# A change to a kernel

A Trainium2 kernel in raw Bass for eight cores. Each change is traced through the code before it is run; then its result is given, and at the end why.

## The kernel

This version passes the check below. Parts that the changes do not touch are left out, as marked.

~~~python
import contextlib
import math
import numpy as np
import ml_dtypes
import concourse.bass as bass
import concourse.mybir as mybir
from concourse.bass_utils import run_bass_kernel_spmd
F32 = mybir.dt.float32
BF16 = mybir.dt.bfloat16
I32 = mybir.dt.int32
I16 = mybir.dt.int16
AF = mybir.ActivationFunctionType
ALU = mybir.AluOpType
NCORE = 8
S = 8192
# ... lines 16 to 23 left out
NTC = 8
# ... lines 25 to 27 left out
NPAIR = NIC // 2
NU = 2 * NPAIR
SUBS = ((0, 11), (11, 21), (21, 32), (32, 43))
KC = (11, 10, 11, 11)
NPC = (21, 22)
NV = 14
NW = 4 * NV
SLOT = ((3, 4, 5, 6, 7, 8, 9, 10, 0, 1, 2, 3, 4, 5, 0, 1, 6, 7, 8, 9, 10),
# ... lines 36 to 58 left out
    [(8, 512, 512), (9, 512, 512), (10, 768, 256), (11, 768, 256)],
]
VW = 130
XORD = [2, 3, 4, 5, 6, 7, 8, 9, 0, 1, 10, 11]
NXS = 4
NXO = 8
NYT = 2
NFK = 28
H_Q = 4
H_O = H_Q + 2 * NH
H_G = H_O + 8 * NHS
H_D = H_G + 4 * NIC
PTOFF = []
_c = 0
for _grp in SGROUPS:
    for _kc, _q0, _n in _grp:
        PTOFF.append((_c, _q0))
        _c += _n
XCD = {(n, jb): k + 1 for k, (n, jb) in enumerate(
    [(n, 0) for n in range(7)] + [(8, 0), (9, 0), (10, 0), (11, 0), (11, 2)])}
XCA = {(n, jb): k + 1 for k, (n, jb) in enumerate(
    [(n, jb) for n in range(12) for jb in range(4) if (n, jb) not in XCD])}
def nrm_at(n, half):
    return 1 + half if n == 0 else 13 + half if n == 11 else n + 2
def rope_q(h, p):
    return (1, 2, 5, 6)[p] if h == 0 else 8 + 4 * (h - 1) + p
ROPE_K = (0, 3, 4, 7)
def o_half(hs, q):
    return 15 * hs + q + 1
def o_bank(hs, tc):
    return 15 * hs + 8 + tc
SLOT_AT, PRIOR = {}, {}
_n = [0] * 11
for _c in range(2):
    _last = {}
    for _j, _s in enumerate(SLOT[_c]):
        _n[_s] += 16
# ... lines 96 to 105 stand in the diff
        return nc.dram_tensor(name, shape, dt, kind="ExternalInput").ap()
    t_xs = din("xs", [12, 128, D], F32)
    t_xt = din("xt", [NJ // 2, 128, 2 * TOWN], F32)
    t_wk = din("wkt", [128, D], F32)
    t_wv = din("wvt", [128, D], F32)
    t_wq = din("wqt", [NH, 128, D], F32)
    t_wo = din("wot", [NHS, 128, NJ * 512], F32)
    t_gq = din("gqt", [NIC, 128, D], I32)
    t_uq = din("uqt", [NIC, 128, D], I32)
    t_dc = din("dct", [NPAIR, 128, 1024], I32)
    t_du = din("dut", [4, NV, 128, 5632], I32)
    t_su = din("sut", [NPAIR, 128, 512], F32)
    t_sdc = din("sdc", [2, 128, 1024], F32)
    t_sdu = din("sdu", [2, NV, 128, 512], F32)
    t_c1 = din("c1", [128, 2 * TOWN + 32], BF16)
    t_c2 = din("c2", [128, 2 * 512 + 24], BF16)
    t_ident = din("ident", [128, 128], BF16)
    t_y = nc.dram_tensor("y", [NJ // 2, 128, 2 * TOWN], F32,
                         kind="ExternalOutput").ap()
    t_xa = nc.dram_tensor("xa", [NJ // 2, 128, 2 * TOWN], F32,
                          kind="Internal").ap()
    t_ysp = nc.dram_tensor("ysp", [4, 128, NPAIR * 512], BF16,
                           kind="Internal").ap()
    BASE = 16512
    A_WR = BASE
    A_XNT = A_WR + 32768
    A_R1 = A_XNT + 65536
    A_R2 = A_R1 + 65536
    def sb(name, shape, dt, off):
        return nc.alloc_sbuf_tensor_at(name, shape, dt, offset=off)
    ring = sb("wr", [128, 8 * 2048], BF16, A_WR)
    wr = [ring[:, 2048 * i:2048 * (i + 1)] for i in range(8)]
    xnt = sb("xnt", [128, NJ * TOWN], BF16, A_XNT)
    xst = [sb(f"xst{i}", [128, D], F32, A_R1 + 16384 * i)
           for i in range(NXS)]
    xnb = [sb(f"xnb{i}", [128, D], BF16, A_R1 + 16384 * i)
# ... lines 142 to 169 left out
    assert o <= 229344
# ... lines 171 to 185 left out
    assert p <= A_PT + 24576
# ... lines 187 to 191 left out
    assert A_W1 + 4096 <= A_QR and A_QR + 4096 + 8192 <= A_PT
    A_SUM = A_PT + 12288
    w67 = [sb(f"w67_{i}", [128, 4096], BF16, a)
           for i, a in enumerate((A_SUM, A_QR + 4096))]
    w1 = [sb(f"w1_{i}", [128, 2048], BF16, a)
          for i, a in enumerate((A_SUM + 8192, A_W1))]
    sg = sb("sg", [128, 2 * TOWN], F32, A_PT)
    yt = [sb(f"yt{i}", [128, 2 * TOWN], BF16, a)
          for i, a in enumerate((A_PT + 8192, A_QR))]
    snap = sb("snap", [128, 1536], F32, A_R1 + 51200)
    cc = sb("cc", [128, 2 * TOWN], F32, A_R1 + 51200 + 6144)
    dring = sb("dr", [128, 11264], BF16, A_WR + 10240)
    sdc = sb("sdc_sb", [128, 1024], F32, A_WR)
# ... lines 205 to 211 left out
    xd = [sb(f"xd{i}", [128, 512], F32,
             A_XNT + 171776 + 2048 * i if i < 4 else
             A_WR + 4096 + 2048 * (i - 4) if i < 7 else A_DW + 5632)
          for i in range(NTC)]
    fy = [{m: sb(f"fy{i}_{m}", [128, 5632], BF16, A_XNT + a)
           for m, a in at_off.items()}
          for i, at_off in enumerate((
# ... lines 219 to 223 left out
    with st:
        ps = st.enter_context(nc.psum_tensor("ps", [128, 4096], F32))
        def bank(i):
            return ps[:, i * 512:(i + 1) * 512]
        def bankbf(i):
            return bank(i).bitcast(BF16)
# ... lines 230 to 243 left out
        xd_io = [sem(f"xd_io{i}") for i in range(NTC)]
        sdc_in, dcc_io = sem("sdc_in"), sem("dcc_io")
        c_made, c_scaled, c_added = sem("c_made"), sem("c_scaled"), sem("c_added")
        dm_made, dprepped, d_formed = sem("dm_made"), sem("dprepped"), sem("d_formed")
# ... lines 248 to 250 left out
        o_made, gu_made = sem("o_made"), sem("gu_made")
# ... lines 252 to 259 left out
        formed, prepped = sem("formed"), sem("prepped")
# ... lines 261 to 269 left out
        for u in range(NU):
# ... lines 271 to 300 left out
        BANK = {5: 0, 2: 1, 4: 2, 3: 3, 1: 4, 7: 5, 6: 6}
        BLOCK = ((2, 0), (1, 3))
        RAW = ((3, 6), (7, 4))
# ... lines 304 to 313 left out
        def gu_at(u, m):
            return 7 * u + ORDER.index(m) + 1
        def y_spilled(p):
            return 16 * (p // NYT + 1)
        def dm_at(w, m):
            return 7 * w + ORDER.index(m) + 1
        def d_operand(w, m):
# ... lines 321 to 327 left out
            return dring[:, o:o + n]
# ... lines 329 to 332 left out
        def gpsimd_program(g):
# ... lines 334 to 357 left out
                hs, q = (i - 8 - H_O) // 8, (i - 8 - H_O) % 8
                g.wait_ge(o_made, o_half(hs, q) if q < 7 else o_bank(hs, 7))
                load(i)
            for u in range(2, NU):
                g.wait_ge(gu_made, gu_at(u - 2, 3))
                load(H_G + 4 * u + 2)
                load(H_G + 4 * u + 3)
                g.wait_ge(gu_made, gu_at(u - 2, 4))
                load(H_G + 4 * u)
                load(H_G + 4 * u + 1)
            def load_pair(c, j):
                k = SLOT[c][j]
                g.dma_start(
                    dring[:, 1024 * k:1024 * k + 1024].bitcast(I16),
                    t_dc[21 * c + j]).then_inc(cw_in[k], 16)
            def load_blocks(w, n):
                c = 256 * KC[w // 28 * 2 + w % 2]
                o = w % 2 * 5632 + n * c
                g.dma_start(
                    dring[:, o:o + c].bitcast(I16),
                    t_du[w // 28 * 2 + w % 2][w // 2 % NV][
                        :, n * c:n * c + c]).then_inc(dw_in[w % 2 * 2 + n], 16)
            for c in range(2):
                for j in range(NPC[c]):
                    if PRIOR[c, j] is not None:
                        g.wait_ge(c_made, c_pair(c, PRIOR[c, j]))
                    elif c == 0:
                        g.wait_ge(gu_made, gu_at(NU - 2, 4) if j < 8
                                  else gu_at(NU - 1, 3))
                    else:
                        w = 26 if SLOT[c][j] < 5 else 27
                        g.wait_ge(dm_made, dm_at(w, 4))
                        g.wait_ge(dprepped, 5 * w + 5)
                    load_pair(c, j)
                for w in range(28 * c, 28 * c + 28):
                    if w == 28 * c:
# ... lines 394 to 400 stand in the diff
                        g.wait_ge(dprepped, 5 * (w - 2) + 5)
                        load_blocks(w, 1)
                        g.wait_ge(dm_made, dm_at(w - 2, 4))
                    load_blocks(w, 0)
        def sync_program(y):
            for c in range(2):
                y.dma_start(
                    xst[0][:, c * 2048:(c + 1) * 2048],
                    t_xs[XORD[0]][:, c * 2048:(c + 1) * 2048]
                ).then_inc(x_in[0] if c else x_in_a, 16)
            for n in range(1, 12):
                if n >= NXS:
                    y.wait_ge(turned, 4 * (n - NXS) + 4)
                y.dma_start(xst[n % NXS][:, :], t_xs[XORD[n]]
                            ).then_inc(x_in[n % NXS], 16)
            def turn(h, b):
                c = h * TOWN + b * 256
                y.wait_ge(blended, 6 * (4 * h + b) + 6)
                y.dma_start_transpose(
                    at[:, c:c + 256].rearrange("p (q t) -> p q t", t=128),
                    ac[b % 2][:, :]).then_inc(at_in[b], 16)
            for i in range(4 * (NH - 1)):
                turn(i // 4, i % 4)
                if i == 4 * (NH - 1) - 2:
                    y.wait_ge(av_made, 4 * (NH - 2) + 4)
                    y.wait_ge(scored, 4 * (NH - 1) + 4)
                    for tc in range(NTC):
                        y.dma_start(xo[tc][:, :], out_at(t_xt, 0, tc)
                                    ).then_inc(xo_io[tc], 16)
            for b in range(4):
                turn(NH - 1, b)
            y.wait_ge(av_made, 4 * NH)
            y.wait_ge(sigmoided, 4 * NH)
            for b in range(4):
                y.wait_ge(at_in[b], 16 * NH)
            y.wait_ge(o_made, o_bank(0, 7))
            for p in range(2):
                y.dma_start(su[p][:, :], t_su[p]).then_inc(su_in[p], 16)
            for tc in range(NTC):
                y.wait_ge(o_added, 8 * (NHS - 1) + tc + 1)
                y.dma_start(out_at(t_xa, NHS - 1, tc),
                            xo[tc][:, :]).then_inc(xo_io[tc], 16)
            def spill(p):
                y.wait_ge(y_made, p + 1)
                y.dma_start(
                    t_ysp[:, :, p * 512:p * 512 + 512].rearrange(
# ... lines 447 to 455 stand in the diff
                    ).then_inc(y_in[i][g], 16)
            for p in range(NPAIR):
                if p + 2 < NPAIR:
                    y.wait_ge(prepped, 5 * (2 * p + 1) + 2)
                    y.dma_start(su[p % 2][:, :], t_su[p + 2]
                                ).then_inc(su_in[p % 2], 16)
                if p:
                    spill(p - 1)
# ... lines 464 to 483 stand in the diff
                y.dma_start(sdu[n % 2][:, :], t_sdu[n // NV][n % NV]
                            ).then_inc(sdu_in[n % 2], 16)
            for n in range(2 * NV):
                c = n // NV
                if n % NV == 0:
                    y.wait_ge(c_scaled, 21 + 22 * c)
                    unit_scales(n)
                    unit_scales(n + 1)
                    for tc in range(4):
                        y.wait_ge(xd_io[tc], 32 * c + 32)
                else:
                    y.wait_ge(dcc_io, 32 * n)
                y.dma_start(dcc[:, :], t_xa[2 + n % NV]).then_inc(dcc_io, 16)
                y.wait_ge(dprepped, 5 * (2 * n + 1) + 2)
                if n % NV + 2 < NV:
                    unit_scales(n + 2)
# ... lines 500 to 516 stand in the diff
            y.wait_ge(dcc_io, 64 * NV)
            for tc in range(NTC):
                y.wait_ge(xd_io[tc], 64)
        def tensor_program(t):
            def wait_copy(n, jb):
                if (n, jb) in XCD:
                    t.wait_ge(copied_v, XCD[(n, jb)])
                else:
                    t.wait_ge(copied_a, XCA[(n, jb)])
            def wait_tile(n):
                for jb in range(4):
                    wait_copy(n, jb)
            def wait_w(i):
                t.wait_ge(w_in[i % 8], w_at(i))
            def turn(n):
                for jb in range(4):
                    b = (5, 6, 7, 4)[jb]
                    if jb % 2 == 0:
                        t.wait_ge(normed, nrm_at(n, jb // 2)
                                  if n in (0, 11) else nrm_at(n, 0))
                    if n == 0 and jb == 0:
                        t.wait_ge(ident_in, 16)
                    if n:
                        wait_copy(n - 1, jb)
                    for k in range(8):
                        j = jb * 8 + k
                        ins = t.transpose(
                            bankbf(b)[:, k * 128:(k + 1) * 128],
                            xnb[n % NXS][:, j * 128:(j + 1) * 128],
                            ident[:, :])
                    ins.then_inc(turned, 1)
            def v_part(n, b=3):
                c0 = n % 4 % (4 if n < 8 else 2) * 128
                wait_tile(n)
                if n == 0:
                    wait_w(2)
                    wait_w(3)
                if n in (4, 8):
                    t.wait_ge(v_copied, n // 4)
                for j in range(NJ):
                    ins = t.matmul(
                        bank(b)[:, c0:c0 + 128],
# ... lines 559 to 561 left out
                ins.then_inc(v_made, 1)
# ... lines 563 to 567 left out
            def k_half(x, n, half, b=2):
                for j in range(half * 16, half * 16 + 16):
                    ins = t.matmul(
                        bank(b)[:, 0:n],
# ... lines 572 to 574 left out
                if half == 1:
                    ins.then_inc(k_made, 1)
            def q_part(h, g):
# ... lines 578 to 583 left out
                for k in range(16):
                    j = half * 16 + k
                    ins = t.matmul(
                        bank(ts)[:, :], wr[i % 8][:, k * 128:(k + 1) * 128],
                        own(ts)(j),
                        start=(j == 0), stop=(j == NJ - 1))
                ins.then_inc(q_made, 1)
            def scores(h, g):
                if h == 0:
                    t.wait_ge(roped, (10, 12, 14, 16)[g])
                elif g < 3:
# ... lines 595 to 601 left out
                for kc, q0, n in SGROUPS[g]:
                    d0 = 0
                    while d0 < n:
                        m = min(n - d0, 512 - (col + d0) % 512)
                        ins = t.matmul(
# ... lines 607 to 612 left out
                ins.then_inc(scored, 1)
            def av(h, b):
# ... lines 615 to 622 left out
                for qi in range(2):
                    qc = 2 * b + qi
                    for part in range(3):
                        for k2 in range(2):
                            kc = 2 * (b + part) + k2
                            off, q0 = PTOFF[kc]
                            ins = t.matmul(
# ... lines 630 to 635 left out
                ins.then_inc(av_made, 1)
# ... lines 637 to 642 left out
            def o_fill(tc, k0, k1):
                for k in range(k0, k1):
                    i = H_O + k // 4
                    t.matmul(
                        bank(tc), w_tile(i, k, tc), at_half(k, tc),
# ... lines 648 to 729 left out
            def pass_half(i, ks, nk, rhs, tcs, inc_at):
                for tc in tcs:
                    for k in ks:
                        ins = t.matmul(
                            bank(tc), w_tile(i, k, tc), rhs(k, tc),
                            start=(k == 0), stop=(k == nk - 1))
                    if tc in inc_at:
                        ins.then_inc(o_made, 1)
            every = range(NTC)
            t.wait_ge(blended, 24 * NH)
            for q in range(7):
                pass_half(H_O + q, range(4 * q, 4 * q + 4), NJ, at_half,
                          range(5, NTC), (7,))
            wait_heads(NH)
            pass_half(H_O + 7, (NH - 1,), NJ, at_half, range(5), every)
            pass_half(H_O + 7, range(28, 32), NJ, at_half, range(5, NTC),
                      every)
            for hs in range(1, NHS):
                for q in range(8):
# ... lines 749 to 751 left out
                    if q == 0:
                        for tc in every:
                            t.wait_ge(o_added, 8 * (hs - 1) + tc + 1)
                            pass_half(i, ks, NJ, at_half, (tc,), (7,))
                    else:
                        pass_half(i, ks, NJ, at_half, every,
                                  every if q == 7 else (7,))
            for u in range(NU):
                for m in ORDER:
                    if u == 0:
                        t.wait_ge(o_added, 8 * (NHS - 1) + BANK[m] + 1)
                    elif m == 5:
                        t.wait_ge(snapped, 3 * u - 2)
                    elif m == 2:
                        t.wait_ge(snapped, 3 * u)
                    elif m == 3:
                        t.wait_ge(joined, 4 * u - 2)
                    elif m == 1:
                        t.wait_ge(joined, 4 * u - 1)
                    elif m == 6:
                        t.wait_ge(joined, 4 * u)
                    if m == 5:
                        t.wait_ge(prepped, 5 * u + 1)
                        if u == 0:
                            t.wait_ge(formed, 4)
                    elif m == 7 and u == 0:
                        t.wait_ge(formed, 5)
                    elif m == 2:
                        t.wait_ge(prepped, 5 * u + 2)
                    elif m == 3:
                        t.wait_ge(prepped, 5 * u + 5)
                    w, x = operand(u, m), FORM[m]
                    for k in range(16):
                        ins = t.matmul(
                            bank(BANK[m]),
                            w[:, k * 128:(k + 1) * 128],
                            x[:, k * 512:(k + 1) * 512],
# ... lines 789 to 809 stand in the diff
                    if j == 0:
                        if c == 0:
                            t.wait_ge(snapped, 3 * NU)
                            t.wait_ge(joined, 4 * NU - 2)
# ... lines 814 to 838 stand in the diff
                            t.wait_ge(dsnapped, 3 * n)
                        elif i == 0 and m == 3:
                            t.wait_ge(djoined, 6 * n - 4)
                        elif i == 0 and m == 1:
                            t.wait_ge(djoined, 6 * n - 1)
                        elif i == 0 and m == 6:
                            t.wait_ge(djoined, 6 * n)
                        if m == 5:
                            t.wait_ge(dprepped, 5 * w + 1)
                            if n % NV == 0:
                                t.wait_ge(d_formed, 10 * c + (5, 8)[i])
                        elif m == 2:
                            t.wait_ge(dprepped, 5 * w + 2)
                        elif m == 3:
                            t.wait_ge(dprepped, 5 * w + 4)
                        elif m == 1:
                            t.wait_ge(dprepped, 5 * w + 5)
                        elif m == 6 and n % NV == 0:
                            t.wait_ge(d_formed, 10 * c + (5, 10)[i])
                        wt = d_operand(w, m)
                        for k in range(kc):
                            ins = t.matmul(
                                bank(BANK[m]), wt[:, k * 128:k * 128 + 128],
                                fy[i][m][:, k * 512:k * 512 + 512],
                                start=(i == 0 and k == 0),
                                stop=(i == 1 and k == kc - 1))
                        ins.then_inc(dm_made, 1)
        def vector_program(v):
            def bn_piece(n, c):
                if n == 0 and c == 0:
                    v.wait_ge(x_in_a, 16)
                elif c == (4 if n == 0 else 0):
                    v.wait_ge(x_in[n % NXS], x_at(n))
                ins = v.bn_stats(bst[n % 2][:, c * 6:(c + 1) * 6],
                                 xst[n % NXS][:, c * 512:(c + 1) * 512])
                if c == 7:
                    ins.then_inc(piece_stat, 1)
# ... lines 876 to 900 left out
            def rope_b(r, dst, src, sin):
# ... lines 902 to 905 left out
                v.tensor_tensor(dst, rt1[:, 0:n], rt2[:, 0:n], ALU.add
                                ).then_inc(roped, 1)
            def k_rope_a(m):
# ... lines 909 to 916 left out
                rope_a(ROPE_K[m], bank(b)[:, 0:n], cos[:, c0:c0 + n],
                       sin[:, c0:c0 + n])
            def k_rope_b(m):
# ... lines 920 to 923 left out
                rope_b(ROPE_K[m], krt[:, kcol:kcol + n], bank(b)[:, 0:n],
                       sin[:, c0:c0 + n])
            def q_rope_a(h, p):
# ... lines 927 to 931 left out
                rope_a(rope_q(h, p),
                       bank(p // 2)[:, p % 2 * 256:p % 2 * 256 + 256],
                       cosq[:, c:c + 256], sinq[:, c:c + 256])
            def q_rope_b(h, p):
                c = p * 256
                rope_b(rope_q(h, p), qr[h % 3][:, c:c + 256],
                       bank(p // 2)[:, p % 2 * 256:p % 2 * 256 + 256],
# ... lines 939 to 990 left out
            for i in range(4 * NH):
# ... lines 992 to 998 left out
                v.tensor_reduce(pairs(dd[p2]), sums, mybir.AxisListType.X,
                                ALU.add).then_inc(blended, 1)
# ... lines 1001 to 1007 left out
                v.tensor_reduce(w12[p2][:, :], pairs(ww[p2]),
                                mybir.AxisListType.X, ALU.add
# ... lines 1010 to 1014 left out
                for qi in range(2):
                    ins = v.scalar_tensor_tensor(
                        ct[qi][:, :], part(qi, 1), w12[p2][:, qi:qi + 1],
                        ct[qi][:, :], ALU.mult, ALU.add)
                ins.then_inc(blended, 1)
# ... lines 1020 to 1022 left out
                for qi in range(2):
                    ins = v.scalar_tensor_tensor(
                        ac[p2][:, qi * 128:(qi + 1) * 128], part(qi, 2),
                        ww[p2][:, 2 * qi + 1:2 * qi + 2], ct[qi][:, :],
                        ALU.mult, ALU.add)
                ins.then_inc(blended, 1)
# ... lines 1029 to 1034 left out
            def times_scale(w, s):
                m, c = w.shape[-1], s.shape[-1]
                return v.scalar_tensor_tensor(
# ... lines 1038 to 1040 left out
                    ALU.add, ALU.mult)
            def scale_tiles(u):
# ... lines 1043 to 1045 left out
                for half in (2, 3, 0, 1):
                    i = H_G + 4 * u + half
                    v.wait_ge(w_in[i % 8], w_at(i))
                    if half == 3:
                        times_scale(ring[:, s + 4096:s + 8192],
                                    scales[:, c + 128:c + 256]
                                    ).then_inc(prepped, 1)
                    if half == 1:
                        times_scale(ring[:, s:s + 4096],
                                    scales[:, c:c + 128]
                                    ).then_inc(prepped, 1)
            def sum_tiles(u):
                s = unit(u) * 2048
                if u >= 2:
                    v.wait_ge(gu_made, 7 * (u - 2) + 7)
                v.wait_ge(prepped, 5 * u + 2)
                v.tensor_tensor(w67[u % 2][:, :], ring[:, s:s + 4096],
                                ring[:, s + 4096:s + 8192], ALU.add
                                ).then_inc(prepped, 1)
                v.tensor_tensor(w1[u % 2][:, :], ring[:, s:s + 2048],
                                ring[:, s + 6144:s + 8192], ALU.add
                                ).then_inc(prepped, 1)
# ... lines 1068 to 1071 left out
                v.wait_ge(prepped, 5 * u + 3)
                v.tensor_tensor(inner, inner, outer, ALU.subtract
                                ).then_inc(prepped, 1)
            mid, ends = cc[:, 0:TOWN], cc[:, TOWN:2 * TOWN]
            def join_mid(u):
                v.wait_ge(snapped, 3 * u + 3)
                v.wait_ge(gu_made, max(gu_at(u, 3), gu_at(u, 4)))
                if u % 2:
                    v.wait_ge(siluted, u // 2 + 1)
                elif u:
                    v.wait_ge(y_made, u // 2)
                v.tensor_tensor(mid, ps[:, 1024:2048], snap[:, 0:1024],
                                ALU.add).then_inc(joined, 1)
                v.tensor_tensor(ends, ps[:, 1024:2048], snap[:, 512:1536],
                                ALU.subtract).then_inc(joined, 1)
            def join_ends(u):
                p = u // 2
                two = ends.rearrange("p (a c) -> p a c", c=512)
                v.wait_ge(gu_made, gu_at(u, 1))
                v.wait_ge(joined, 4 * u + 2)
                v.tensor_tensor(
                    two, bank(BANK[1]).unsqueeze(1).broadcast_to(
                        [128, 2, 512]), two, ALU.add).then_inc(joined, 1)
                v.wait_ge(gu_made, 7 * u + 7)
                v.wait_ge(joined, 4 * u + 3)
                v.tensor_tensor(ends, ps[:, 2560:3584], ends, ALU.add
# ... lines 1098 to 1104 left out
            def add_out(hs):
                for tc in range(NTC):
                    v.wait_ge(xo_io[tc], 32 * hs + 16)
                    v.wait_ge(o_made, o_bank(hs, tc))
                    v.tensor_tensor(xo[tc][:, :], bank(tc), xo[tc][:, :],
                                    ALU.add).then_inc(o_added, 1)
            def scale_pair(c, j):
                k = SLOT[c][j]
                v.wait_ge(cw_in[k], SLOT_AT[c, j])
                v.wait_ge(sdc_in, 16 * c + 16)
                o = 512 if 21 * c + j == NPAIR - 1 else 0
                times_scale(dring[:, 1024 * k:1024 * k + 1024],
                            sdc[:, o:o + 512]).then_inc(c_scaled, 1)
            def form_y(c, i, m, x, y, op):
                n = KC[2 * c + i] * 512
                v.tensor_tensor(fy[i][m][:, 0:n], fy[i][x][:, 0:n],
                                fy[i][y][:, 0:n], op).then_inc(d_formed, 1)
            def scale_blocks(w):
                c, n, kc = w // 28, w // 2, KC[w // 28 * 2 + w % 2]
                v.wait_ge(sdu_in[n % 2], 16 * (n // 2 + 1))
                for half in (1, 0):
# ... lines 1126 to 1128 left out
                    if c == 0 or w % 2 == 0:
                        ins = times_scale(dring[:, o:o + kc * 256], scales)
                    else:
                        tail = sdu[n % 2][:, 256 + half * 128:384 + half * 128]
                        for a in (o, o + kc * 128):
                            times_scale(dring[:, a:a + 1280], scales)
                            ins = times_scale(dring[:, a + 1280:a + 1408],
                                              tail)
                    ins.then_inc(dprepped, 1)
            def sum_blocks(w):
                kc = KC[w // 28 * 2 + w % 2]
                o, z = w % 2 * 5632, kc * 128
                if w >= 2:
                    v.wait_ge(dm_made, 7 * (w - 1))
                if w % 28 == 1:
                    v.wait_ge(xd_io[7], 32 * (w // 28) + 32)
                v.wait_ge(dprepped, 5 * w + 2)
                v.tensor_tensor(dw67[w % 2][:, 0:2 * z],
                                dring[:, o:o + 2 * z],
                                dring[:, o + 2 * z:o + 4 * z], ALU.add
                                ).then_inc(dprepped, 1)
                inner = dring[:, o + z:o + 3 * z].rearrange(
                    "p (a c) -> p a c", c=z)
                outer = dring[:, o:o + 4 * z].rearrange(
                    "p (a c) -> p a c", c=z)[:, 0:4:3, :]
                v.wait_ge(dprepped, 5 * w + 3)
                v.tensor_tensor(inner, inner, outer, ALU.subtract
                                ).then_inc(dprepped, 1)
                if w:
                    v.wait_ge(dm_made, dm_at(w - 1, 1))
                v.tensor_tensor(dw1[:, 0:z], dring[:, o:o + z],
                                dring[:, o + 3 * z:o + 4 * z], ALU.add
                                ).then_inc(dprepped, 1)
            d_mid, d_ends = dcc[:, 0:TOWN], dcc[:, TOWN:2 * TOWN]
            def unit_mid(n):
                v.wait_ge(dcc_io, 32 * n + 16)
                v.wait_ge(dm_made, max(dm_at(2 * n + 1, 3),
                                       dm_at(2 * n + 1, 4)))
                v.tensor_tensor(d_mid, ps[:, 1024:2048], d_mid, ALU.add
                                ).then_inc(djoined, 1)
                v.tensor_tensor(d_ends, ps[:, 1024:2048], d_ends, ALU.add
                                ).then_inc(djoined, 1)
                v.wait_ge(dsnapped, 3 * n + 3)
                v.wait_ge(djoined, 6 * n + 1)
                v.tensor_tensor(d_mid, d_mid, dsnap[:, 0:1024], ALU.add
                                ).then_inc(djoined, 1)
                v.wait_ge(djoined, 6 * n + 2)
                v.tensor_tensor(d_ends, d_ends, dsnap[:, 512:1536],
                                ALU.subtract).then_inc(djoined, 1)
            def unit_ends(n):
                two = d_ends.rearrange("p (a c) -> p a c", c=512)
                v.wait_ge(dm_made, dm_at(2 * n + 1, 1))
                v.wait_ge(djoined, 6 * n + 4)
                v.tensor_tensor(
                    two, bank(BANK[1]).unsqueeze(1).broadcast_to(
                        [128, 2, 512]), two, ALU.add).then_inc(djoined, 1)
                v.wait_ge(dm_made, 7 * (2 * n + 2))
# ... lines 1186 to 1191 stand in the diff
                    if j == 10:
                        for g in range(2):
                            v.wait_ge(y_in[0][g], 64 * (c + 1))
                        if c == 0:
                            v.wait_ge(gu_made, 7 * NU)
                            v.wait_ge(y_made, NPAIR)
                        else:
                            v.wait_ge(dm_made, 7 * (28 - 1))
                        form_y(c, 0, 1, 3, 4, ALU.add)
                    elif j == 11:
                        form_y(c, 0, 2, 6, 4, ALU.add)
                    elif j == 12:
                        form_y(c, 0, 5, 3, 7, ALU.add)
                    elif j == 18:
                        v.wait_ge(c_made, c_pair(c, 10))
                        v.wait_ge(d_formed, 10 * c + 3)
                        form_y(c, 0, 7, 7, 4, ALU.subtract)
                        form_y(c, 0, 6, 6, 3, ALU.subtract)
                for g in range(2):
                    v.wait_ge(y_in[1][g], 64 * (c + 1))
                if c == 0:
                    for p in (NPAIR - 2, NPAIR - 1):
                        v.wait_ge(y_out[p % NYT], y_spilled(p))
                else:
                    v.wait_ge(dm_made, 7 * 28)
# ... lines 1217 to 1229 stand in the diff
            a11, a21, a12, a22 = (x_block(i) for i in range(4))
            for hs in range(NHS):
                if hs == NHS - 1:
                    form(1, a11, a22, ALU.add, 1)
                    form(2, a21, a22, ALU.add, 3)
                    form(6, a21, a11, ALU.subtract)
                    scale_tiles(0)
                    form(5, a11, a12, ALU.add, 5)
                add_out(hs)
            sum_tiles(0)
            v.wait_ge(formed, 4)
            form(7, a12, a22, ALU.subtract)
            for u in range(NU):
# ... lines 1243 to 1251 stand in the diff
            for c in range(2):
                first_columns(c, 4)
                for w in range(28 * c, 28 * c + 28):
                    if w % 28 < 27:
                        scale_blocks(w + 1)
                    elif c == 0:
                        for j in range(4):
                            scale_pair(1, j)
                    if w % 2:
                        unit_mid(w // 2)
                    if w % 28 < 27:
                        sum_blocks(w + 1)
                    if w % 2:
                        unit_ends(w // 2)
        def scalar_program(s):
            s.dma_start(ident[:, :], t_ident).then_inc(ident_in, 16)
            def root(n):
                p = n % 2
                s.wait_ge(stat, n + 1)
                s.activation(sd[p][:, :], mv[p][:, 1:2], AF.Sqrt,
                             bias=epst[:, :], scale=1.0).then_inc(rooted, 1)
            def normal(n):
                w = D // 2 if n in (0, 11) else D
                s.wait_ge(shift, n + 1)
                for c in range(0, D, w):
                    if c:
                        s.wait_ge(normed, nrm_at(n, 0))
                    s.activation(
                        xnb[n % NXS][:, c:c + w], xst[n % NXS][:, c:c + w],
                        AF.Identity, bias=nmr[n % 2][:, :],
                        scale=rstd[n % 2][:, :]).then_inc(normed, 1)
            def x_copy(n, *jbs):
                for jb in jbs:
                    b = (5, 6, 7, 4)[jb]
                    s.wait_ge(turned, 4 * n + jb + 1)
                    s.activation(
# ... lines 1288 to 1290 left out
            def v_copy(last_n, n, kc, b=3):
                s.wait_ge(v_made, last_n + 1)
                s.activation(
                    vaug[:, :].rearrange("p (k n) -> p k n", n=VW)[
                        :, kc:kc + n, 0:128],
                    bank(b)[:, 0:n * 128].rearrange("p (k n) -> p k n", n=128),
# ... lines 1297 to 1334 left out
            for i in range(4 * NH):
# ... lines 1336 to 1339 left out
                for qi in range(2):
                    ins = s.activation(
# ... lines 1342 to 1344 left out
                ins.then_inc(weighed, 1)
            def store(hs):
                for tc in range(NTC):
                    s.wait_ge(o_added, 8 * hs + tc + 1)
                    s.dma_start(out_at(t_xa, hs, tc),
                                xo[tc][:, :]).then_inc(xo_io[tc], 16)
            def load(hs):
                for tc in range(NTC):
                    s.wait_ge(xo_io[tc], 32 * hs)
                    s.dma_start(xo[tc][:, :], out_at(t_xt, hs, tc)
                                ).then_inc(xo_io[tc], 16)
            for hs in range(NHS - 1):
                store(hs)
                load(hs + 1)
            def keep(u, m, *cols):
                s.wait_ge(gu_made, gu_at(u, m))
                for c in cols:
                    s.activation(snap[:, c:c + 512], bank(BANK[m]),
                                 AF.Identity, bias=0.0, scale=1.0
                                 ).then_inc(snapped, 1)
            for u in range(NU):
                p = u // 2
                if u:
                    s.wait_ge(joined, 4 * u - 2)
                keep(u, 5, 512)
                keep(u, 2, 0, 1024)
                if u % 2:
                    if p == 0:
                        for tc in range(NTC):
                            s.wait_ge(xo_io[tc], 32 * NHS)
                    s.wait_ge(joined, 4 * u)
                    if p:
                        s.wait_ge(y_made, p)
                    s.activation(sg[:, :], cc[:, :], AF.Silu, bias=0.0,
                                 scale=1.0).then_inc(siluted, 1)
            def load_first(c, tc):
                s.dma_start(xd[tc][:, :], out_at(t_xa, 0, tc)
                            ).then_inc(xd_io[tc], 16)
            for c in range(2):
                if c:
# ... lines 1385 to 1390 stand in the diff
                    s.wait_ge(dm_made, 7 * 28)
                else:
                    s.wait_ge(gu_made, gu_at(NU - 1, 1))
                load_first(c, 7)
                if c:
# ... lines 1396 to 1403 stand in the diff
                    s.wait_ge(xd_io[tc], 32 * c + 32)
                for n in range(NV * c, NV * c + NV):
                    if n % NV:
                        s.wait_ge(djoined, 6 * n - 2)
                    for m, cols in ((5, (512,)), (2, (0, 1024))):
                        s.wait_ge(dm_made, dm_at(2 * n + 1, m))
                        for o in cols:
                            s.activation(
                                dsnap[:, o:o + 512], bank(BANK[m]),
                                AF.Identity, bias=0.0, scale=1.0
                                ).then_inc(dsnapped, 1)
        with nc.Block() as blk:
            blk.sync(sync_program)
            blk.gpsimd(gpsimd_program)
            blk.tensor(tensor_program)
            blk.vector(vector_program)
            blk.scalar(scalar_program)
    return nc
OUT_ORDER = ((0, 1), (1, 0), (0, 0), (1, 1))
def pack_out(x):
    x = x.reshape(2, 512, NJ // 2, 2, 128)
    return np.ascontiguousarray(np.stack(
        [x[t, :, :, n].transpose(1, 2, 0) for n, t in OUT_ORDER], 2
    ).reshape(NJ // 2, 128, 2 * TOWN))
def unpack_out(y):
    x = np.empty((2, 512, NJ // 2, 2, 128), np.float32)
    y = y.reshape(NJ // 2, 128, 4, 512)
    for i, (n, t) in enumerate(OUT_ORDER):
        x[t, :, :, n] = y[:, :, i].transpose(2, 0, 1)
    return x.reshape(TOWN, D)
def _rope_tables():
    inv = (1.0 / (10000.0 ** (np.arange(0, DH, 2, dtype=np.float32) / DH))
           ).astype(np.float32)
    tpos = np.arange(S, dtype=np.float32)
    f = np.outer(tpos, inv)
    cosf = np.zeros((S, DH), np.float32)
# ... lines 1440 to 1455 left out
def kernel(L0_attn_x, L0_attn_Wq, L0_attn_Wk, L0_attn_Wv, L0_attn_Wo,
# ... lines 1457 to 1477 left out
    for which, s in enumerate((gate_s, up_s)):
# ... lines 1479 to 1482 left out
    sdc = np.stack([np.concatenate([sdt[0, :, 0:512], sdt[0, :, 0:512]], 1),
# ... lines 1484 to 1507 left out
    for i, (p0, p1) in enumerate(SUBS):
        part = blocks[p0:p1].transpose(3, 2, 4, 1, 0, 5).reshape(NV, 128, -1)
# ... lines 1510 to 1513 left out
    for c in range(NCORE):
# ... lines 1515 to 1529 left out
        in_maps.append(dict(
# ... lines 1531 to 1534 left out
            sdc=sdc, sdu=sdu,
# ... lines 1536 to 1549 left out
~~~

## The check

Each version is built for the chip and then run in the instruction-level simulator with its race detector on. The run must end, and the outputs must be finite and agree with the reference within bounds. A version can fail by a data race, a semaphore race, a deadlock, NaN or inf, wrong values, a read of memory that it has not written, or a refusal by the build. The simulator fills memory that was never written with NaN and refuses most reads of bytes that still belong to an earlier tile. The race detector takes semaphore waits and drains, with what follows from them, as order. Queue order serves between TensorE's matmuls and transposes, except in the row-tile case below; on another engine it does not order a compute instruction's write after an earlier compute instruction's read, whatever the distance. It also counts as data races, when nothing orders them, two engines on one PSUM bank and 32-partition quadrant, reads included; two matmuls from different row tiles of one tiling mode into one bank and quadrant; and two Pool instructions in which different Q7 cores both read or both write the same 16 partitions, the cores being counted from each operand's start partition. A wait on an engine's compute instruction covers its earlier compute instructions. Most reads of SBUF or PSUM bytes last written under another tensor's name are refused, padding included.

## Change 1, to the kernel above

~~~diff
--- before.py
+++ after.py
@@ -96,10 +96,12 @@
         SLOT_AT[_c, _j] = _n[_s]
         PRIOR[_c, _j] = _last.get(_s)
         _last[_s] = _j
+LAST4 = (7, 0, 1, 2, 3, 4, 5, 6)
 def c_pair(c, j):
-    return 28 * c + j + 1
+    assert j < NPC[c] - 4
+    return 25 * c + j + 1
 def c_bank(c, tc):
-    return 28 * c + NPC[c] + tc
+    return 25 * c + NPC[c] - 4 + LAST4.index(tc) + 1
 def build_nc():
     nc = bass.Bass("TRN2", target_bir_lowering=False)
     def din(name, shape, dt):
@@ -394,7 +396,7 @@
                         g.wait_ge(c_made, c_pair(c, 15 + c))
                         load_blocks(w, 1)
                     elif w == 28 * c + 1:
-                        g.wait_ge(c_made, 28 * c + NPC[c] + 7)
+                        g.wait_ge(c_made, c_bank(c, 6))
                         load_blocks(w, 1)
                     else:
                         g.wait_ge(dm_made, dm_at(w - 2, 3))
@@ -447,9 +449,10 @@
                         "b p t -> p b t"),
                     yt[p % NYT][:, :].rearrange("p (b t) -> p b t", t=512)
                 ).then_inc(y_out[p % NYT], 16)
-            def raw(c, i, m):
+            def raw(c, i, g, *ms):
                 p0, p1 = SUBS[2 * c + i]
-                for g, (a, b) in enumerate(((p0, p0 + 4), (p0 + 4, p1))):
+                a, b = (p0, p0 + 4) if g == 0 else (p0 + 4, p1)
+                for m in ms:
                     y.dma_start(
                         fy[i][m][:, (a - p0) * 512:(b - p0) * 512],
                         t_ysp[PLACE[m]][:, a * 512:b * 512]
@@ -464,20 +467,19 @@
             for p in (NPAIR - 3, NPAIR - 2):
                 y.wait_ge(y_out[p % NYT], y_spilled(p))
             y.wait_ge(gu_made, gu_at(NU - 1, 5))
-            raw(0, 0, 3)
+            raw(0, 0, 0, 3)
             y.wait_ge(gu_made, gu_at(NU - 1, 2))
-            raw(0, 0, 7)
+            y.dma_start(sdc[:, :], t_sdc[0]).then_inc(sdc_in, 16)
+            raw(0, 0, 0, 7)
             y.wait_ge(gu_made, gu_at(NU - 1, 3))
-            raw(0, 0, 6)
-            y.dma_start(sdc[:, :], t_sdc[0]).then_inc(sdc_in, 16)
+            raw(0, 0, 0, 6)
+            raw(0, 0, 1, 3, 7, 6)
             y.wait_ge(gu_made, gu_at(NU - 1, 1))
-            raw(0, 0, 4)
-            raw(0, 1, 3)
-            y.wait_ge(gu_made, gu_at(NU - 1, 6))
-            raw(0, 1, 6)
+            raw(0, 0, 0, 4)
+            raw(0, 0, 1, 4)
             y.wait_ge(gu_made, gu_at(NU - 1, 7))
-            raw(0, 1, 7)
-            raw(0, 1, 4)
+            raw(0, 1, 0, 3, 7, 6, 4)
+            raw(0, 1, 1, 3, 7, 6, 4)
             spill(NPAIR - 1)
             y.wait_ge(y_out[(NPAIR - 1) % NYT], y_spilled(NPAIR - 1))
             def unit_scales(n):
@@ -500,17 +502,13 @@
                 if n == NV - 1:
                     y.dma_start(sdc[:, :], t_sdc[1]).then_inc(sdc_in, 16)
                     y.wait_ge(dm_made, dm_at(2 * n, 4))
-                    raw(1, 0, 3)
-                    raw(1, 0, 4)
+                    raw(1, 0, 0, 3, 4)
                     y.wait_ge(dm_made, dm_at(2 * n, 7))
-                    raw(1, 0, 6)
-                    raw(1, 0, 7)
-                    y.wait_ge(dm_made, dm_at(2 * n + 1, 4))
-                    raw(1, 1, 3)
-                    raw(1, 1, 4)
+                    raw(1, 0, 0, 6, 7)
+                    raw(1, 0, 1, 3, 4, 6, 7)
                     y.wait_ge(dm_made, dm_at(2 * n + 1, 7))
-                    raw(1, 1, 6)
-                    raw(1, 1, 7)
+                    raw(1, 1, 0, 3, 4, 6, 7)
+                    raw(1, 1, 1, 3, 4, 6, 7)
                 y.wait_ge(djoined, 6 * n + 6)
                 y.dma_start((t_xa, t_y)[c][2 + n % NV], dcc[:, :]
                             ).then_inc(dcc_io, 16)
@@ -789,21 +787,21 @@
                             start=(k == 0),
                             stop=(k == 15))
                     ins.then_inc(gu_made, 1)
-            def pair_banks(c, j, banks, last=False):
-                i, k = j // 11, j % 11
+            def pair_banks(c, js, banks):
                 for tc in banks:
-                    for kt in range(2):
-                        o = SLOT[c][j] * 1024 + kt * 512 + tc // 2 * 128
-                        ins = t.matmul(
-                            bank(tc), dring[:, o:o + 128],
-                            fy[i][RAW[kt][tc % 2]][:, k * 512:k * 512 + 512],
-                            start=(j == 0 and kt == 0),
-                            stop=(last and kt == 1))
-                    if last:
-                        ins.then_inc(c_made, 1)
+                    for j in js:
+                        i, k = j // 11, j % 11
+                        for kt in range(2):
+                            o = SLOT[c][j] * 1024 + kt * 512 + tc // 2 * 128
+                            ins = t.matmul(
+                                bank(tc), dring[:, o:o + 128],
+                                fy[i][RAW[kt][tc % 2]][
+                                    :, k * 512:k * 512 + 512],
+                                start=(j == 0 and kt == 0),
+                                stop=(j == NPC[c] - 1 and kt == 1))
                 return ins
             for c in range(2):
-                for j in range(NPC[c]):
+                for j in range(NPC[c] - 4):
                     if j in (0, 4, 11, 15):
                         t.wait_ge(y_in[j // 11][j % 11 // 4], 64 * (c + 1))
                     t.wait_ge(c_scaled, 21 * c + j + 1)
@@ -814,25 +812,28 @@
                         else:
                             t.wait_ge(dsnapped, 3 * NV)
                             t.wait_ge(djoined, 6 * NV - 4)
-                        pair_banks(c, 0, (0, 1, 2, 3, 7))
+                        pair_banks(c, (0,), (0, 1, 2, 3, 7))
                     elif j == 1:
-                        pair_banks(c, 1, (0, 1, 2, 3, 7))
+                        pair_banks(c, (1,), (0, 1, 2, 3, 7))
                         if c == 0:
                             t.wait_ge(joined, 4 * NU)
                         else:
                             t.wait_ge(djoined, 6 * NV)
-                        pair_banks(c, 0, (4, 5, 6)).then_inc(c_made, 1)
-                        pair_banks(c, 1, (4, 5, 6)).then_inc(c_made, 1)
-                    elif j < NPC[c] - 1:
-                        pair_banks(c, j, every).then_inc(c_made, 1)
+                        pair_banks(c, (0,), (4, 5, 6)).then_inc(c_made, 1)
+                        pair_banks(c, (1,), (4, 5, 6)).then_inc(c_made, 1)
                     else:
-                        pair_banks(c, j, every, True)
+                        pair_banks(c, (j,), every).then_inc(c_made, 1)
+                t.wait_ge(c_scaled, 21 * c + NPC[c])
+                for tc in LAST4:
+                    pair_banks(c, range(NPC[c] - 4, NPC[c]), (tc,)
+                               ).then_inc(c_made, 1)
                 for w in range(28 * c, 28 * c + 28):
                     n, i = w // 2, w % 2
                     kc = KC[2 * c + i]
                     for m in ORDER:
                         if i == 0 and n % NV == 0:
-                            t.wait_ge(c_added, 8 * c + BANK[m] + 1)
+                            t.wait_ge(c_added,
+                                      8 * c + LAST4.index(BANK[m]) + 1)
                         elif i == 0 and m == 5:
                             t.wait_ge(dsnapped, 3 * n - 2)
                         elif i == 0 and m == 2:
@@ -1186,6 +1187,12 @@
                 v.wait_ge(djoined, 6 * n + 5)
                 v.tensor_tensor(d_ends, ps[:, 2560:3584], d_ends, ALU.add
                                 ).then_inc(djoined, 1)
+            def add_first(c, banks):
+                for tc in banks:
+                    v.wait_ge(xd_io[tc], 32 * c + 16)
+                    v.wait_ge(c_made, c_bank(c, tc))
+                    v.tensor_tensor(xd[tc][:, :], bank(tc), xd[tc][:, :],
+                                    ALU.add).then_inc(c_added, 1)
             def first_columns(c, j0):
                 for j in range(j0, NPC[c]):
                     scale_pair(c, j)
@@ -1217,13 +1224,10 @@
                 form_y(c, 1, 1, 3, 4, ALU.add)
                 form_y(c, 1, 2, 6, 4, ALU.add)
                 form_y(c, 1, 5, 3, 7, ALU.add)
+                add_first(c, LAST4[0:4])
                 scale_blocks(28 * c)
-                for tc in range(NTC):
-                    v.wait_ge(xd_io[tc], 32 * c + 16)
-                    v.wait_ge(c_made, c_bank(c, tc))
-                    v.tensor_tensor(xd[tc][:, :], bank(tc), xd[tc][:, :],
-                                    ALU.add).then_inc(c_added, 1)
                 sum_blocks(28 * c)
+                add_first(c, LAST4[4:8])
                 v.wait_ge(d_formed, 10 * c + 8)
                 form_y(c, 1, 7, 7, 4, ALU.subtract)
                 form_y(c, 1, 6, 6, 3, ALU.subtract)
@@ -1243,9 +1247,11 @@
                 if u + 1 < NU:
                     scale_tiles(u + 1)
                 else:
+                    join_mid(u)
                     for j in range(4):
                         scale_pair(0, j)
-                join_mid(u)
+                if u + 1 < NU:
+                    join_mid(u)
                 if u + 1 < NU:
                     sum_tiles(u + 1)
                 join_ends(u)
@@ -1385,6 +1391,7 @@
                     s.wait_ge(djoined, 6 * NV - 2)
                 else:
                     s.wait_ge(gu_made, gu_at(NU - 1, 4))
+                s.wait_ge(c_made, c_pair(c, 6))
                 for tc in (4, 5, 6):
                     load_first(c, tc)
                 if c:
@@ -1396,8 +1403,8 @@
                     s.wait_ge(dcc_io, 32 * NV)
                 for tc in range(4):
                     load_first(c, tc)
-                for tc in range(NTC):
-                    s.wait_ge(c_added, 8 * c + tc + 1)
+                for n, tc in enumerate(LAST4):
+                    s.wait_ge(c_added, 8 * c + n + 1)
                     s.dma_start(out_at((t_xa, t_y)[c], 0, tc), xd[tc][:, :]
                                 ).then_inc(xd_io[tc], 16)
                 for tc in (4, 5, 6):
~~~

### Trace

1. Hunks in diff order.
 - `c_pair`/`c_bank`: `c_made` is renumbered to 25 counts for c=0, with `LAST4` as bank order.
 - Pool: `load_blocks(28c+1, 1)` waits on `c_bank(c, 6)`.
 - `raw`: takes a column group g and a list of m.
 - Sync, c=0: the raw loads are regrouped, and the `sdc` load moves from after `gu_at(NU - 1, 3)` to after `gu_at(NU - 1, 2)`.
 - Sync, c=1: the raw loads are regrouped.
 - `pair_banks`: takes several j, and the last four pairs run bank by bank.
 - `c_added` waits use `LAST4.index`.
 - Vector: `add_first` is split around `scale_blocks` and `sum_blocks`.
 - Vector: the last `join_mid` comes before `scale_pair(0, j)`.
 - Scalar: new wait `c_pair(c, 6)`; stores follow `LAST4`.

2. `c_made` counts. For c=0, pairs 0..16 give 17 increments and the banks give 8, total 25. `c_bank(0, 7)` = 17+0+1 = 18 and `c_bank(0, 6)` = 25. For c=1, 18 pairs take the count from 25 to 43; banks are 44..51 and `c_bank(1, 6)` = 51. Every wait matches its own increment.

3. Does the assert in `c_pair` fire? SLOT[0] gives PRIOR values 0,1,2,8,9,3,4,5,6,7 for j=11..20, all below 17. `c_pair(c, 15 + c)` gives j=15 and 16 against limits 17 and 18. Pairs 10 and 6 are fine. SLOT[1] is left out.

4. Pool loads against the later pairs. For w=0, the blocks take dring elements 0..5632, slots 0..5. The last users in c=0 are j=14,15,10,11,12,13, covered by `c_pair(0, 15)`. For w=1 the elements are 5632..11264; pairs 16..20 use slots 6..10, and count 25 covers every matmul on them.

5. `y_in` counts, c=0. For [0][0] the loads are 3, 7, 6, 4, so 64. For [0][1] they are 3, 7, 6 and then 4, so 64. Both groups of i=1 get four. In c=1, [0][0] gets 3,4 and 6,7, and the rest get four each. Every wait is 64(c+1), a full count. Each raw load of c=0 is issued at the same wait as before or a later one.

6. The `sdc` load now moves earlier. `sdc` is `sb("sdc_sb", [128, 1024], F32, A_WR)`: 4096 bytes at A_WR. `ring` also starts at A_WR, and `wr[0]` is 2048 bf16, the same 4096 bytes. Does the last unit use slot 0?
 Loads use slot i%8 with i = H_G+4u+half. H_G = 4 + 2·NH + 8·NHS; NH's own line is left out, but `pass_half(H_O + 7, (NH - 1,), NJ, ...)` closes the sum whose stop is at k = NJ-1 = 31, so NH = 32 and H_G mod 8 = 4. NU = 2·NPAIR is even, so NU-1 is odd and its slots start at (4+4)%8 = 0.
 The Pool waits agree: c=0 pairs with j<8 use dring slots 3..10, starting at byte 10240+6144 = 16384 (ring slots 4..7), and wait on unit NU-2; the others wait on unit NU-1. Ring slot 0 therefore belongs to unit NU-1.

7. Who reads slot 0 in unit NU-1? With s=0, `sum_tiles` has three readers on Vector: `ring[:, s:s + 4096]` into w67, `ring[:, s:s + 2048]` into w1, and `inner, inner, outer` with an outer that, by the matching `sum_blocks` code, is blocks 0 and 3 (its own definition is left out). The first two are printed and suffice. On TensorE, m=2 waits only for `prepped, 5 * u + 2`, the scaling of halves 0 and 1.

8. Does `gu_at(NU - 1, 2)` follow `sum_tiles(NU - 1)`? The waits in tensor_program give the sequence: m=5 needs `prepped` 5u+1, m=2 needs 5u+2, m=3 needs 5u+5. The sync waits go 5, 2, 3, 1 likewise; ORDER's own line is left out. With NPAIR = 43 (KC sums to 43), u=85: m=2 needs prepped 427, while the sums make 428, 429 and 430. Vector does `scale_tiles(85)`, `join_mid(84)`, `sum_tiles(85)`, so a wait for 427 covers none of the sums. The other wait of m=2, `snapped, 3 * u` = 255, comes from Scalar's keeps of unit 84, which wait on `gu_made` and `joined` 4·84-2, all before the sums.

9. Could sync itself have an earlier wait covering the sums? Its last `prepped` wait is p=40: 5·81+2 = 407. `spill(NPAIR - 2)` waits `y_made` 42, from pair 41, units 82 and 83. The waits on `y_out` cover those spills, and `gu_at(NU - 1, 5)` needs prepped 426. None reaches 428.
 So the write of `sdc` to slot 0 is unordered with the Vector reads of slot 0 in w67 and w1. Before the change the wait was for m=3, which waits prepped 5u+5 and so followed all three sums. The Trainium skill's architecture page says engines run in parallel and synchronize only through semaphores; here no semaphore links them.

10. Remaining places. `add_first(c, LAST4[0:4])` waits `c_bank` for banks 7, 0, 1, 2. `c_added` runs 1..8 in LAST4 order, and BANK values 0..6 give indices 1..7, so the TensorE waits name the right add. Splitting the adds around `sum_blocks(28c)` closes no cycle: that call needs `dprepped` and, for c=1, old `dm_made` counts. In-place `form_y(c, 1, 7, ...)` comes after the add of bank 6, hence after all pair matmuls.

11. Is the last `join_mid` harmful ahead of `scale_pair`? It needs snapped 3u+3 and m=3/m=4 of unit 85, and neither needs a scaled pair. That closes on the `gu_made` waits. Scalar's new `c_pair(c, 6)` depends on pairs 0..6, whose inputs (dring, `fy`, `joined` or `djoined`) need no `xd` load; no cycle.

12. Weighing. Counts, slots and adds hold. The moved `sdc` load lacks any order against the Vector sums of the last unit on the same 4096 bytes. That is missing on every schedule for a detector that takes only waits and drains as order, whether or not the sums happen to finish first in time. The forecast is a data race in SBUF at A_WR.

Verdict before the run: it fails with a data race (chance of passing: 5 in 100).

### Result

The version failed with a data race.

~~~text
RaceCondition: Single-core race (core 0)
WRITE(sdc_sb_116) without proper synchronization with prior op READ(wr_43) which is DVE instruction #2576, but this WRITE is only synchronized with DVE instructions through #2572. The current op is SDMA packets on HWDGE queue of SP (qSPDynamicHW) engines 0,1,2,3,4,5,6,7,8,9,10,11,12,13,14,15 (#243 on engine 0).
Prior Instruction I-31001 : DVE TensorTensor out=[dt.bfloat16@w1_1_109_set:[[2048, 128], [1, 2048]]] in=[dt.bfloat16@wr_43_set:[[16384, 128], [1, 2048]], dt.bfloat16@wr_43_set+6144:[[16384, 128], [1, 2048]]] op=AluOpType.add  update:S[prepped]++1
Current Instruction I-632 :  SP DMACopy out=[dt.float32@sdc_sb_116_set:[[1024, 128], [1, 1024]]] in=[dt.float32@sdc_set:[[1024, 128], [1, 1024]]] queue=qSPDynamicHW mode=Copy oob_is_err=True cce_op=AluOpType.bypass single_packet=False ant_dge_precooked=True  update:S[sdc_in]+=16
~~~

## Trying a fix

Steps 7 to 9 found it. WRITE(sdc_sb_116) is SP's moved `sdc` load; READ(wr_43), DVE #2576, is the `w1` sum of unit 85, whose increment brings `prepped` to 429. The load is ordered only through #2572. A wait for 5 * NU = 430 also covers the later subtract.

~~~diff
--- before.py
+++ after.py
@@ -470,4 +470,5 @@
             raw(0, 0, 0, 3)
             y.wait_ge(gu_made, gu_at(NU - 1, 2))
+            y.wait_ge(prepped, 5 * NU)
             y.dma_start(sdc[:, :], t_sdc[0]).then_inc(sdc_in, 16)
             raw(0, 0, 0, 7)
~~~

Count 430 follows all three sums, and the wait for m=2 stays in front, so the Vector and TensorE readers of slot 0 should be finished. Unit 85 already needs 430 for m=3, before any scaled pair, so no cycle is expected. The load keeps its early place. The remaining risk is a second fault hidden behind this one, for instance in the split adds or left-out buffer offsets. Chance of passing: 84 in 100.

The patched version passed the check.

The run confirms that the added wait closes the reported race and shows no second fault; the patched version was not run on a chip. It cures the fault and keeps the early place in the program. The `sdc` load, and `raw(0, 0, 0, 7)` queued behind it, now wait for count 430. That the last subtract reads slot 0 rests on left-out lines. Moving the load back behind `gu_at(NU - 1, 3)` would also order it.

## Why change 1 failed

The deciding rule comes from the code's waits and the Trainium skill's architecture page: engines run in parallel and synchronize only through semaphores, so a load may overwrite bytes that other engines read only when its waits cover every such reader. Before the change, the wait of m=3, `t.wait_ge(prepped, 5 * u + 5)`, stood behind `gu_at(NU - 1, 3)` and protected the load. A chip could compute wrong values too, if scales land in the weights before they are summed; it was not run.

The trace in hindsight. Steps 6 to 9 decided it, and their counts hold.

A false word: step 7 says m=2 "waits only for" `prepped, 5 * u + 2`. It also waits for `snapped, 3 * u`, which step 8 adds and rightly finds no cover. Step 4 overstates the blocks of w=1: `KC[1]` is 10, so they end at element 5632 + 5120 = 10752, not 11264; its conclusion stands. In step 6, "the others wait on unit NU-1" holds only for j = 8, 9 and 10, since pairs from j = 11 have a `PRIOR` and wait on `c_made`. Step 11 leaves out the wait of `join_mid(85)` for `siluted` 43, which Scalar makes after `join_ends(84)` and which needs no scaled pair.

Step 6 inferred NH = 32, and step 8 left the order of products open because ORDER is not printed. The message's read at offset 0 of the ring settles the slot, and the cover it reports settles that m=2 does not bring the `w1` sum.

The pass of the patched version bears out steps 2 to 5, 10 and 11 in the simulator, apart from the wording corrected above. The trace named no second fault.

To carry over. When a DMA load is moved to an earlier wait, list every earlier reader and writer of the bytes it overwrites, aliased names included, and check that the waits before the load cover each of them, directly or through a chain of waits.
